# A change to a kernel

A Trainium2 kernel in Tile for eight cores. Each change is traced through the code before it is run; then its result is given, and at the end why.

## The inputs

From the reference program:

~~~python
kernel_name = 'mk_metaformer_d1_conv_nhwc256_r2_977fab'
~~~

The reference program's inputs, by name, type and shape, before any split over the cores:

~~~text
x: bfloat16 [4, 32, 32, 128]
L0_conv_w_offset: bfloat16 [3, 3, 128, 27]
L0_conv_b_offset: bfloat16 [27]
L0_conv_filt: bfloat16 [128, 128, 3, 3]
L0_ffn_gate_w: bfloat16 [128, 8]
L0_ffn_gate_b: bfloat16 [8]
L0_ffn_W1: bfloat16 [8, 128, 256]
L0_ffn_b1: bfloat16 [8, 256]
L0_ffn_W2: bfloat16 [8, 256, 128]
L0_ffn_b2: bfloat16 [8, 128]
~~~

## The kernel

This version passes the check below.

~~~python
import numpy as np
import concourse.bass as bass
from concourse import mybir
F32 = mybir.dt.float32
BF16 = mybir.dt.bfloat16
F16 = mybir.dt.float16
ALU = mybir.AluOpType
ACT = mybir.ActivationFunctionType
CORES = 8
TILES = 4
CHUNKS = 6
E = 8
def input_shard_spec():
    return {"x": (("core_a", "core_b"), None, None, None)}
def kernel(tc, ins, outs):
    nc = tc.nc
    out = outs[0]
    x = ins["x"].rearrange("b h w c -> (b h w) c")
    p = np.arange(128)
    a, w = p // 32, p % 32
    base = np.zeros((128, 27), np.float32)
    base[:, 0:9] = (a + 2)[:, None]
    base[:, 9:18] = w[:, None] + (np.arange(9) % 3)[None, :] - 1
    tie = np.tile(-1e-6 * np.arange(8, dtype=np.float32), (128, 1))
    const_np = np.concatenate(
        [
            np.eye(128, dtype=np.float32),
            base,
            np.tile(np.arange(32, dtype=np.float32), (128, 1)),
            tie,
            a[:, None],
            a[:, None] + 4,
            np.ones((128, 1)),
        ],
        axis=1,
    ).astype(np.float32)
    const_dram = nc.inline_tensor(np.ascontiguousarray(const_np), name="const_tab")
    flags_np = np.zeros((2, 128, 2), np.float32)
    flags_np[0, :, 0] = np.where(p < 64, 1e-6, 3e38)
    flags_np[1, :, 0] = np.where(p < 64, 3e38, 1e-6)
    flags_np[1, :, 1] = 16
    flags_dram = nc.inline_tensor(flags_np.reshape(256, 2), name="flag_tab")
    zeros_dram = nc.inline_tensor(np.zeros((1, 1024), np.float32), name="zero_tab")
    with (
        tc.sbuf_pool(name="cst", bufs=1) as cst,
        tc.sbuf_pool(name="wk", bufs=2) as wk,
        tc.sbuf_pool(name="big", bufs=1) as big,
        tc.psum_pool(name="pA", bufs=2) as pA,
        tc.psum_pool(name="pB", bufs=4) as pB,
        tc.psum_pool(name="pO", bufs=2) as pO,
    ):
        nc.scalar.preload_act_table(ACT.Gelu)
        xg = big.tile([128, 4, 2, 128], BF16, name="xg")
        nc.sync.dma_start(
            out=xg[:].rearrange("p g e c -> p g (e c)"), in_=x.rearrange("(g p e) c -> p g (e c)", p=128, e=2)
        )
        filt = cst.tile([128, 1152], BF16, name="filt")
        nc.sync.dma_start(out=filt[:], in_=ins["L0_conv_filt"].rearrange("f c i j -> f (c i j)"))
        half = nc.sync.partition_id() % 2
        vhalf = nc.vector.partition_id() % 2
        xl = big.tile([128, TILES, 128], BF16, name="xl")
        flags = cst.tile([128, 2], F32, name="flags")
        cf = cst.tile([128, 198], F32, name="cf")
        woff = cst.tile([128, 9, 27], BF16, name="woff")
        boff = cst.tile([128, 27], BF16, name="boff")
        gw = cst.tile([128, 8], BF16, name="gw")
        gbb = cst.tile([128, 8], BF16, name="gbb")
        gwb = cst.tile([128, 8], BF16, name="gwb")
        w1b = cst.tile([128, 8, 256], BF16, name="w1b")
        b2p = cst.tile([128, 128], BF16, name="b2p")
        w1 = cst.tile([128, 8, 256], BF16, name="w1")
        w2 = cst.tile([128, 8, 2, 128], BF16, name="w2")
        warm = cst.tile([128, 512], BF16, name="warm")
        nc.vector.memset(warm[:], 0.5)
        for i in range(10):
            pw = pB.tile([128, 512], F32, name="pw", tag="B")
            nc.tensor.matmul(pw[:], lhsT=warm[:, 0:128], rhs=warm[:], start=True, stop=True)
        def keep_warm(n):
            pw = pA.tile([128, 512], F32, name="pw2", tag="A")
            for _ in range(n):
                nc.tensor.matmul(pw[:], lhsT=warm[:, 0:128], rhs=warm[:], start=True, stop=True)
        nc.scalar.dma_start(out=cf[:], in_=const_dram[:, :])
        nc.sync.dma_start(out=flags[:], in_=flags_dram[bass.ds(half * 128, 128), :])
        nc.sync.dma_start(out=xl[:], in_=x[bass.ds(half * 512, 512), :].rearrange("(j p) c -> p j c", p=128))
        nc.scalar.dma_start(out=woff[:], in_=ins["L0_conv_w_offset"].rearrange("i j c o -> c (i j) o"))
        nc.scalar.dma_start(
            out=boff[:], in_=ins["L0_conv_b_offset"].rearrange("(a o) -> a o", a=1).broadcast_to([128, 27])
        )
        nc.sync.dma_start(out=w1[1:128], in_=ins["L0_ffn_W1"][:, 1:128, :].rearrange("e d h -> d e h"))
        nc.sync.dma_start(
            out=w1b[1:128],
            in_=ins["L0_ffn_W1"][:, 0:1, :].rearrange("e a h -> a e h").broadcast_to([127, 8, 256]),
        )
        nc.sync.dma_start(out=w1[0:1], in_=ins["L0_ffn_b1"].rearrange("(a e) h -> a e h", a=1))
        nc.sync.dma_start(
            out=w1b[0:1].rearrange("a e h -> a (e h)"), in_=zeros_dram[:, :].bitcast(BF16)
        )
        nc.sync.dma_start(out=gw[:], in_=ins["L0_ffn_gate_w"][:, :])
        nc.sync.dma_start(out=gwb[:], in_=ins["L0_ffn_gate_w"][0:1, :].broadcast_to([128, 8]))
        nc.sync.dma_start(
            out=gbb[:], in_=ins["L0_ffn_gate_b"].rearrange("(a o) -> a o", a=1).broadcast_to([128, 8])
        )
        nc.gpsimd.memset(b2p[:], 0.0)
        nc.sync.dma_start(out=b2p[0:8, :], in_=ins["L0_ffn_b2"][:, :])
        nc.sync.dma_start(out=w2[:], in_=ins["L0_ffn_W2"].rearrange("e (k h) d -> h e k d", k=2))
        ident = cst.tile([128, 128], F16, name="ident")
        identb = cst.tile([128, 128], BF16, name="identb")
        basec = cst.tile([128, 27], F32, name="basec")
        mhalf = cst.tile([128, 8], F32, name="mhalf")
        iota = cf[:, 155:187]
        lo_y, hi_y, ones = cf[:, 195:196], cf[:, 196:197], cf[:, 197:198]
        xT = [big.tile([128, CHUNKS * 128], F16, name=f"xT{i}") for i in range(3)]
        xTr = [v[:].rearrange("c (r w) -> c r w", w=32) for v in xT]
        EDGE = {0: slice(31, 32), 2: slice(0, 1)}
        Z = [[big.tile([128, 3, 128], F16, name=f"Z{ki}_{j}") for j in range(5)] for ki in range(3)]
        filtT = cst.tile([128, 9, 128], F16, name="filtT")
        SEQ = [1, 2, 0, 3]
        POS = {t: divmod(i, 2) for i, t in enumerate(SEQ)}
        offA = big.tile([128, TILES, 27], F32, name="offA")
        off = [offA[:, t] for t in range(TILES)]
        mkA = big.tile([128, TILES, 9], F32, name="mkA")
        okA = big.tile([128, TILES, 9], F32, name="okA")
        tres = [big.tile([128, 2, 128], F32, name=f"tres{q}") for q in range(2)]
        far = big.tile([128, TILES, 128], F16, name="far")
        xn2T = [big.tile([128, 2, 128], F16, name=f"xn2T{q}") for q in range(2)]
        xn2s = [big.tile([128, 128], F16, name=f"xn2_{t}") for t in range(TILES)]
        cwp = [big.tile([128, 2, 128], F16, name=f"cwp{q}") for q in range(2)]
        cw3 = big.tile([128, 8], F32, name="cw3")
        w1c = cst.tile([128, 8, 256], F16, name="w1c")
        gwc = cst.tile([128, 8], F16, name="gwc")
        gbt = cst.tile([128, 8], F32, name="gbt")
        nc.gpsimd.memset(mhalf[:], -0.5)
        for kj, col in EDGE.items():
            nc.gpsimd.memset(xTr[kj][:, :, col], 0.0)
        nc.gpsimd.tensor_copy(identb[:], cf[:, 0:128])
        def xgroup(g, e):
            return xg[:, bass.ds(vhalf * 2 + g if g < 2 else 2 - vhalf, 1), e, :].rearrange("p a c -> p (a c)")
        mv = [big.tile([128, 2, 2], F32, name=f"mv{g}") for g in range(3)]
        rs = [big.tile([128, 2], F32, name=f"rs{g}") for g in range(3)]
        xn = [big.tile([128, 2, 128], F16, name=f"xn{g}") for g in range(3)]
        pxs, sts = [None] * 3, [None] * 3
        def ln_stats(g):
            st = wk.tile([128, 2, 6], F32, name="st")
            for i in range(2):
                nc.vector.bn_stats(st[:, i, :], xgroup(g, i))
            sts[g] = st
        def ln_rstd(g):
            for i in range(2):
                nc.vector.bn_aggr(mv[g][:, i, :], sts[g][:, i, :])
            if g < 2:
                nc.vector.tensor_scalar_add(rs[g][:], mv[g][:, :, 1], 1e-6)
            else:
                nc.gpsimd.tensor_tensor(rs[g][:], mv[g][:, :, 1], flags[:, 0:1].to_broadcast([128, 2]), ALU.add)
            nc.gpsimd.tensor_tensor(rs[g][:], rs[g][:], mhalf[:, 0:2], ALU.pow)
        def ln_norm(g):
            for i in range(2):
                nc.vector.tensor_scalar(
                    xn[g][:, i, :], xgroup(g, i), mv[g][:, i, 0:1], rs[g][:, i : i + 1], ALU.subtract, ALU.mult
                )
        def ln_px(g):
            px = pB.tile([128, 2, 128], F16, name="px", tag="B")
            for i in range(2):
                nc.tensor.transpose(px[:, i, :], xn[g][:, i, :], ident[:])
            pxs[g] = px
        def ln_copy(g, copy):
            px = pxs[g]
            def put(kj, at, n, q):
                copy(
                    xT[kj][:, at : at + n].rearrange("c (q e) -> c e q", e=2), px[:, :, q : q + n // 2]
                )
            if g < 2:
                for kj in (0, 2, 1):
                    put(kj, 128 + 256 * g, 256, 0)
                    if kj != 1:
                        nc.gpsimd.memset(xTr[kj][:, 4 + 8 * g : 12 + 8 * g, EDGE[kj]], 0.0)
            else:
                for kj in (0, 2):
                    put(kj, 96, 32, 112)
                    put(kj, 640, 32, 0)
                    nc.gpsimd.memset(xTr[kj][:, 3:21:17, EDGE[kj]], 0.0)
                put(1, 0, 128, 64)
                put(1, 640, 128, 0)
        def filt_transposes():
            fv = filt[:].rearrange("f (c k) -> f k c", k=9)
            for g in range(3):
                pt = pB.tile([128, 3, 128], BF16, name="pt", tag="B")
                for k in range(3):
                    nc.tensor.transpose(pt[:, k, :], fv[:, 3 * g + k, :], identb[:])
                nc.scalar.copy(filtT[:, 3 * g : 3 * g + 3, :], pt[:])
        def make_off(ts):
            n = len(range(TILES)[ts])
            po = pO.tile([128, n, 27], F32, name="po", tag="O")
            for i, t in enumerate(range(TILES)[ts]):
                for k in range(9):
                    ki, kj = divmod(k, 3)
                    r = 4 * t + 3 + ki
                    nc.tensor.matmul(
                        po[:, i, :],
                        lhsT=xT[kj][:, 32 * r + kj - 1 : 32 * r + kj + 127],
                        rhs=woff[:, k, :],
                        start=(k == 0),
                        stop=(k == 8),
                    )
            nc.vector.tensor_tensor(
                offA[:, ts], po[:], basec[:].unsqueeze(1).to_broadcast([128, n, 27]), ALU.add
            )
            nc.scalar.activation(mkA[:, ts], offA[:, ts, 18:27], ACT.Tanh, scale=0.5)
        def near_mask(ts, between=None):
            nc.vector.tensor_scalar(okA[:, ts], offA[:, ts, 0:9], lo_y, None, ALU.is_ge)
            if between:
                between()
            nc.vector.scalar_tensor_tensor(
                okA[:, ts], offA[:, ts, 0:9], hi_y, okA[:, ts], ALU.is_le, ALU.mult
            )
        def make_z(j, ki):
            pz = pB.tile([128, 3, 128], F32, name="pz", tag="B")
            r = 4 * j + 1 + ki
            nc.tensor.matmul(
                pz[:],
                lhsT=xT[1][:, 32 * r : 32 * r + 128],
                rhs=filtT[:, 3 * ki : 3 * ki + 3, :],
                start=True,
                stop=True,
            )
            nc.scalar.copy(Z[ki][j][:], pz[:])
        SLOT = {t: i % 2 for i, t in enumerate(SEQ)}
        dds = [big.tile([128, 9, 40], F32, name=f"dd{i}") for i in range(2)]
        das = [big.tile([128, 9, 40], F16, name=f"da{i}") for i in range(2)]
        mks = [big.tile([128, 2, 9], F16, name=f"mk{i}") for i in range(3)]
        MK = {1: mks[0][:, 0], 2: mks[1][:, 0], 0: mks[2][:, 0], 3: mks[2][:, 1]}
        hhs = [big.tile([128, 9, 40], F16, name=f"hh{i}") for i in range(2)]
        hys = [big.tile([128, 9, 8, 2], F16, name=f"hy{i}") for i in range(2)]
        def hat_dist(t, eng, ks=slice(0, 9)):
            dd, n = dds[SLOT[t]][:, ks], ks.stop - ks.start
            eng.tensor_tensor(
                dd[:, :, 0:32],
                off[t][:, 9:18][:, ks].unsqueeze(2).to_broadcast([128, n, 32]),
                iota.unsqueeze(1).to_broadcast([128, n, 32]),
                ALU.subtract,
            )
            eng.tensor_tensor(
                dd[:, :, 32:40],
                off[t][:, 0:9][:, ks].unsqueeze(2).to_broadcast([128, n, 8]),
                iota[:, 0:8].unsqueeze(1).to_broadcast([128, n, 8]),
                ALU.subtract,
            )
        def hat_abs(t, ks=slice(0, 9)):
            nc.scalar.activation(das[SLOT[t]][:, ks], dds[SLOT[t]][:, ks], ACT.Abs)
        def hat_mask(ts, m):
            n = len(range(TILES)[ts])
            nc.gpsimd.tensor_scalar(mkA[:, ts], mkA[:, ts], 0.5, 0.5, ALU.mult, ALU.add)
            nc.gpsimd.tensor_tensor(mks[m][:, 0:n], mkA[:, ts], okA[:, ts], ALU.mult)
        def hat_values(t, ks=slice(0, 9)):
            nc.vector.tensor_scalar(hhs[SLOT[t]][:, ks], das[SLOT[t]][:, ks], 1.0, -1.0, ALU.min, ALU.add)
        def hat_rows(t, ks=slice(0, 9)):
            hh, hy, n = hhs[SLOT[t]][:, ks], hys[SLOT[t]][:, ks], ks.stop - ks.start
            nc.vector.tensor_tensor(
                hy,
                hh[:, :, 32:40].unsqueeze(3).to_broadcast([128, n, 8, 2]),
                MK[t][:, ks].unsqueeze(2).unsqueeze(3).to_broadcast([128, n, 8, 2]),
                ALU.mult,
            )
        ENDS = slice(0, 4, 3)
        STEPS = [(t, ki) for t in SEQ for ki in range(3)]
        STs, pss, Ss, pcs = {}, {}, {}, {}
        def products(t, ki):
            hh, hy = hhs[SLOT[t]], hys[SLOT[t]]
            ST = wk.tile([128, 3, 8, 16, 2], F16, name="ST", bufs=4)
            ks = slice(3 * ki, 3 * ki + 3)
            nc.vector.tensor_tensor(
                ST[:],
                hy[:, ks].unsqueeze(3).to_broadcast([128, 3, 8, 16, 2]),
                hh[:, ks, 0:32]
                .rearrange("p k (a b) -> p k a b", b=2)
                .unsqueeze(2)
                .to_broadcast([128, 3, 8, 16, 2]),
                ALU.mult,
            )
            STs[t, ki] = ST
        def transposes(t, ki):
            ps = pB.tile([128, 3, 2, 128], F16, name="ps", tag="B")
            for kj in range(3):
                for ch in range(2):
                    nc.tensor.transpose(
                        ps[:, kj, ch, :],
                        STs[t, ki][:, kj, 4 * ch : 4 * ch + 4].rearrange("p a b c -> p (a b c)"),
                        ident[:],
                    )
            s = wk.tile([128, 3, 2, 128], F16, name="S", bufs=4)
            if ki < 2 or t == 1:
                nc.scalar.copy(s[:], ps[:])
            else:
                nc.vector.tensor_copy(s[:], ps[:])
            Ss[t, ki] = s
        def gather(t, ki):
            if ki == 0:
                pcs[t] = pO.tile([128, 128], F32, name="pc", tag="O")
                nc.tensor.matmul(pcs[t][:], lhsT=identb[:], rhs=xl[:, t, :], start=True, stop=False)
            for kj in range(3):
                for ch in range(2):
                    nc.tensor.matmul(
                        pcs[t][:],
                        lhsT=Ss[t, ki][:, kj, ch, :],
                        rhs=Z[ki][t + ch][:, kj, :],
                        start=False,
                        stop=False,
                    )
        ln2 = {}
        def residual(t):
            q, i = POS[t]
            pc = pcs[t]
            nc.tensor.matmul(pc[:], lhsT=ident[:], rhs=far[:, t, :], start=False, stop=True)
            nc.scalar.copy(tres[q][:, i, :], pc[:])
        def ln2_stats(t):
            st2 = wk.tile([128, 6], F32, name="st2")
            mv2 = wk.tile([128, 2], F32, name="mv2")
            nc.vector.bn_stats(st2[:], tres[POS[t][0]][:, POS[t][1], :])
            nc.vector.bn_aggr(mv2[:], st2[:])
            rs2 = wk.tile([128, 1], F32, name="rs2")
            nc.vector.tensor_scalar_add(rs2[:], mv2[:, 1:2], 1e-5)
            nc.gpsimd.tensor_tensor(rs2[:], rs2[:], mhalf[:, 0:1], ALU.pow)
            ln2[t] = (mv2, rs2)
        def ln2_norm(t):
            mv2, rs2 = ln2[t]
            q, i = POS[t]
            tc.keep_in_program_order(
                nc.vector.tensor_scalar(
                    xn2s[t][:, 1:128], tres[q][:, i, 1:128], mv2[:, 0:1], rs2[:], ALU.subtract, ALU.mult
                )
            )
        def ln2_transpose(t):
            q, i = POS[t]
            pt2 = pA.tile([128, 128], F16, name="pt2", tag="A")
            tc.keep_in_program_order(nc.tensor.transpose(pt2[:], xn2s[t][:], ident[:]))
            nc.scalar.copy(xn2T[q][:, i, :], pt2[:])
        lgs, m8s, ths, cwTs, paccs = {}, {}, {}, {}, {}
        def gate_a(t):
            q, i = POS[t]
            pg = pA.tile([128, 8], F32, name="pg", tag="A")
            tc.keep_in_program_order(
                nc.tensor.matmul(pg[:], lhsT=xn2T[q][:, i, :], rhs=gwc[:], start=True, stop=True)
            )
            lg = wk.tile([128, 8], F32, name="lg")
            m8 = wk.tile([128, 8], F32, name="m8")
            z = wk.tile([128, 8], F32, name="z")
            th = wk.tile([128, 8], F32, name="th")
            nc.vector.tensor_tensor(lg[:], pg[:], gbt[:], ALU.add)
            nc.vector.max(m8[:], lg[:])
            nc.vector.tensor_scalar(z[:], lg[:], m8[:, 0:1], None, ALU.subtract)
            nc.scalar.activation(th[:], z[:], ACT.Tanh, scale=0.5)
            lgs[t], m8s[t], ths[t] = lg, m8, th
        def gate_b(t):
            q, i = POS[t]
            lg, m8, th = lgs[t], m8s[t], ths[t]
            den = wk.tile([128, 8], F32, name="den")
            ex = wk.tile([128, 8], F32, name="ex")
            sm = wk.tile([128, 1], F32, name="sm")
            sel = wk.tile([128, 8], F32, name="sel")
            nc.vector.tensor_scalar(den[:], th[:], -1.0, 1.0, ALU.mult, ALU.add)
            nc.vector.reciprocal(den[:], den[:])
            nc.vector.scalar_tensor_tensor(ex[:], th[:], 1.0, den[:], ALU.add, ALU.mult, accum_out=sm[:])
            nc.vector.scalar_tensor_tensor(sel[:], lg[:], m8[:, 1:2], ex[:], ALU.is_ge, ALU.mult)
            nc.vector.reciprocal(sm[:], sm[:])
            nc.vector.tensor_scalar_mul(cwp[q][:, i, 0:8], sel[:], sm[:])
            if t == SEQ[-1]:
                nc.vector.tensor_scalar_mul(cw3[:], sel[:], sm[:])
        def expert_bias(t):
            q, i = POS[t]
            pct = pA.tile([128, 128], F16, name="pct", tag="A")
            nc.tensor.transpose(pct[:], cwp[q][:, i, :], ident[:])
            cwTs[t] = wk.tile([128, 128], F16, name="cwT", bufs=4)
            nc.scalar.copy(cwTs[t][:], pct[:])
        hs, mines = {}, {}
        def ffn_up(t, g):
            ph = pB.tile([128, 2, 2, 128], F32, name="ph", tag="B")
            for j in range(2):
                for kc in range(2):
                    nc.tensor.matmul(
                        ph[:, j, kc, :],
                        lhsT=w1c[:, 2 * g + j, 128 * kc : 128 * kc + 128],
                        rhs=xn2T[POS[t][0]][:, POS[t][1], :],
                        start=True,
                        stop=True,
                    )
            h = wk.tile([128, 2, 2, 128], BF16, name="h", bufs=8)
            nc.scalar.activation(h[:], ph[:], ACT.Gelu)
            hs[t, g] = h
        def ffn_down(t, gs):
            n = 2 * len(gs)
            py = pB.tile([128, n, 128], F32, name="py", tag="B")
            for j in range(n):
                h = hs[t, gs[j // 2]]
                for kc in range(2):
                    nc.tensor.matmul(
                        py[:, j, :],
                        lhsT=h[:, j % 2, kc, :],
                        rhs=w2[:, 2 * gs[0] + j, kc, :],
                        start=(kc == 0),
                        stop=(kc == 1),
                    )
            q, i = POS[t]
            ys = wk.tile([128, n, 128], F16, name="ys", bufs=3)
            nc.vector.tensor_tensor(
                ys[:], py[:], cwp[q][:, i, 2 * gs[0] : 2 * gs[0] + n].unsqueeze(2).to_broadcast([128, n, 128]), ALU.mult
            )
            return ys
        def ffn_bias(t):
            nc.tensor.matmul(paccs[t][:], lhsT=cwTs[t][:], rhs=b2p[:], start=SEQ.index(t) < 2, stop=False)
        def ffn_acc(t, ys, n, last):
            if last is False:
                paccs[t] = pO.tile([128, 128], F32, name="pacc", tag="O")
            for j in range(n):
                nc.tensor.matmul(
                    paccs[t][:], lhsT=ident[:], rhs=ys[:, j, :], start=(j == 0 and last is False), stop=(last is True and j == n - 1)
                )
        def ffn_out(t):
            q, i = POS[t]
            mines[t] = big.tile([128, 128], BF16, name=f"mine{t}")
            return nc.vector.tensor_add(mines[t][:], paccs[t][:], tres[q][:, i, :])
        def ffn_last(t):
            q, i = POS[t]
            mines[t] = big.tile([128, 128], BF16, name=f"mine{t}")
            py = pB.tile([128, 2, 128], F32, name="pyl", tag="B")
            ys = wk.tile([128, 2, 128], F16, name="ysl")
            for j in range(2):
                for kc in range(2):
                    nc.tensor.matmul(
                        py[:, j, :], lhsT=hs[t, 3][:, j, kc, :], rhs=w2[:, 6 + j, kc, :], start=(kc == 0), stop=(kc == 1)
                    )
            for j in range(2):
                nc.scalar.mul(ys[:, j, :], py[:, j, :], cw3[:, 6 + j : 7 + j])
            return ys
        ov = out.rearrange("b h w c -> (b h w) c").rearrange("(r t p) c -> p t r c", r=8, t=TILES, p=128)
        def far_samples():
            bad = big.tile([128, TILES, 9], F32, name="bad")
            nc.vector.tensor_mul(bad[:], mkA[:], okA[:])
            nc.vector.tensor_sub(bad[:], mkA[:], bad[:])
            ya = big.tile([128, TILES, 9], F32, name="ya")
            for t in range(TILES):
                for ki in range(3):
                    nc.vector.tensor_scalar(
                        ya[:, t, 3 * ki : 3 * ki + 3],
                        off[t][:, 3 * ki : 3 * ki + 3],
                        flags[:, 1:2],
                        float(ki - 3 + 4 * t),
                        ALU.add,
                        ALU.add,
                    )
            hxa = big.tile([128, TILES, 9, 32], F16, name="hxa")
            for t in range(TILES):
                dx = wk.tile([128, 9, 32], F32, name="dx")
                nc.vector.tensor_tensor(
                    dx[:],
                    off[t][:, 9:18].unsqueeze(2).to_broadcast([128, 9, 32]),
                    iota.unsqueeze(1).to_broadcast([128, 9, 32]),
                    ALU.subtract,
                )
                nc.vector.scalar_tensor_tensor(dx[:], dx[:], -1.0, dx[:], ALU.mult, ALU.max)
                nc.vector.tensor_scalar(hxa[:, t], dx[:], 1.0, -1.0, ALU.min, ALU.add)
            facc = big.tile([128, TILES, 128], F32, name="facc")
            nc.vector.memset(facc[:], 0.0)
            with tc.For_i(0, 8) as c:
                xc = wk.tile([128, 128], BF16, name="xc")
                nc.sync.dma_start(out=xc[:], in_=x[bass.ds(c * 128, 128), :])
                stc = wk.tile([128, 6], F32, name="stc")
                mvc = wk.tile([128, 2], F32, name="mvc")
                nc.vector.bn_stats(stc[:], xc[:])
                nc.vector.bn_aggr(mvc[:], stc[:])
                rsc = wk.tile([128, 1], F32, name="rsc")
                nc.vector.tensor_scalar_add(rsc[:], mvc[:, 1:2], 1e-6)
                nc.gpsimd.tensor_tensor(rsc[:], rsc[:], mhalf[:, 0:1], ALU.pow)
                nmc = wk.tile([128, 1], F32, name="nmc")
                nc.vector.scalar_tensor_tensor(nmc[:], mvc[:, 0:1], -1.0, rsc[:], ALU.mult, ALU.mult)
                xnc = wk.tile([128, 128], F16, name="xnc")
                nc.vector.tensor_scalar(xnc[:], xc[:], rsc[:], nmc[:], ALU.mult, ALU.add)
                pxc = pA.tile([128, 128], F16, name="pxc", tag="A")
                nc.tensor.transpose(pxc[:], xnc[:], ident[:])
                xcT = wk.tile([128, 128], F16, name="xcT")
                nc.vector.tensor_copy(xcT[:], pxc[:])
                zc = wk.tile([128, 9, 128], F16, name="zc")
                for ki in range(3):
                    pz = pA.tile([128, 3, 128], F32, name="pzc", tag="A")
                    nc.tensor.matmul(
                        pz[:], lhsT=xcT[:], rhs=filtT[:, 3 * ki : 3 * ki + 3, :], start=True, stop=True
                    )
                    nc.vector.tensor_copy(zc[:, 3 * ki : 3 * ki + 3, :], pz[:])
                for t in range(TILES):
                    dy = wk.tile([128, 9, 4], F32, name="dy")
                    nc.vector.tensor_tensor(
                        dy[:],
                        ya[:, t].unsqueeze(2).to_broadcast([128, 9, 4]),
                        iota[:, 0:4].unsqueeze(1).to_broadcast([128, 9, 4]),
                        ALU.subtract,
                    )
                    nc.vector.scalar_tensor_tensor(dy[:], dy[:], -1.0, dy[:], ALU.mult, ALU.max)
                    nc.vector.tensor_scalar(dy[:], dy[:], 1.0, -1.0, ALU.min, ALU.add)
                    hyc = wk.tile([128, 9, 4], F16, name="hyc")
                    nc.vector.tensor_tensor(
                        hyc[:], dy[:], bad[:, t].unsqueeze(2).to_broadcast([128, 9, 4]), ALU.mult
                    )
                    sf = wk.tile([128, 9, 128], F16, name="sf")
                    for ki in range(3):
                        ks = slice(3 * ki, 3 * ki + 3)
                        SF = wk.tile([128, 3, 4, 32], F16, name="SF")
                        nc.vector.tensor_tensor(
                            SF[:],
                            hyc[:, ks].unsqueeze(3).to_broadcast([128, 3, 4, 32]),
                            hxa[:, t, ks].unsqueeze(2).to_broadcast([128, 3, 4, 32]),
                            ALU.mult,
                        )
                        psf = pA.tile([128, 3, 128], F16, name="psf", tag="A")
                        for kj in range(3):
                            nc.tensor.transpose(
                                psf[:, kj, :], SF[:, kj].rearrange("p a b -> p (a b)"), ident[:]
                            )
                        nc.vector.tensor_copy(sf[:, ks], psf[:])
                    pf = pA.tile([128, 128], F32, name="pf", tag="A")
                    for k in range(9):
                        nc.tensor.matmul(
                            pf[:], lhsT=sf[:, k, :], rhs=zc[:, k, :], start=(k == 0), stop=(k == 8)
                        )
                    nc.vector.tensor_add(facc[:, t, :], facc[:, t, :], pf[:])
                nc.vector.tensor_scalar_add(ya[:], ya[:], -4.0)
            nc.vector.tensor_copy(far[:], facc[:])
        def ffn_consts():
            tc.keep_in_program_order(nc.gpsimd.tensor_tensor(gbt[:], cf[:, 187:195], gbb[:], ALU.add))
            tc.keep_in_program_order(nc.gpsimd.tensor_tensor(gwc[:], gw[:], gwb[:], ALU.subtract))
            for t in range(TILES):
                nc.gpsimd.memset(xn2s[t][:, 0:1], 1.0)
            for q in range(2):
                nc.gpsimd.memset(cwp[q][:], 0.0)
        def make_w1c(e, eng):
            tc.keep_in_program_order(
                eng.tensor_tensor(w1c[:, e, :], w1[:, e, :], w1b[:, e, :], ALU.subtract)
            )
        cnt = cst.tile([128, 1], F32, name="cnt")
        near = cst.tile([1, 1], mybir.dt.int32, name="near")
        def count_near():
            pn = pA.tile([1, 1], F32, name="pn", tag="A")
            nc.tensor.matmul(pn[:], lhsT=cnt[:], rhs=ones, start=True, stop=True)
            nc.vector.tensor_copy(near[:], pn[:])
        def step(g):
            t, ki = STEPS[g]
            ahead = g + 1 if g < 3 else g + 2
            if ahead < len(STEPS) and g != 2:
                products(*STEPS[ahead])
            transposes(t, ki)
            if g == 1:
                ln_px(2)
            elif g == 2:
                hat_rows(2)
                make_off(ENDS)
                hat_dist(0, nc.gpsimd)
                hat_dist(3, nc.gpsimd)
                products(*STEPS[3])
            if g:
                gather(*STEPS[g - 1])
            if g == 1:
                ln_copy(2, nc.vector.tensor_copy)
                hat_values(2)
            for zj, zk in {
                0: [(1, 2), (2, 2)],
                1: [(3, 0)],
                2: [(3, 1)],
                3: [(3, 2)],
                4: [(0, 0)],
                5: [(0, 1)],
                6: [(0, 2)],
                7: [(4, 0)],
                8: [(4, 1)],
                9: [(4, 2)],
            }.get(g, []):
                make_z(zj, zk)
            if g == 0:
                ln_norm(2)
                hat_abs(2)
                for e in range(2):
                    make_w1c(e, nc.gpsimd)
            elif g == 2:
                near_mask(ENDS, lambda: products(*STEPS[4]))
                nc.vector.reduce_sum(cnt[:], okA[:].rearrange("p t k -> p (t k)"), axis=mybir.AxisListType.X)
                hat_mask(ENDS, 2)
                hat_abs(0)
                nc.gpsimd.memset(far[:], 0.0)
                for e in range(2, 8):
                    make_w1c(e, nc.gpsimd)
            elif g == 3:
                hat_values(0)
                count_near()
                hat_rows(0)
            elif g == 4:
                hat_abs(3)
            elif g == 5:
                hat_values(3)
                hat_rows(3)
                residual(1)
                ln2_stats(1)
                ffn_consts()
            elif g == 6:
                residual(2)
                ln2_stats(2)
            elif g == 7:
                ln2_norm(1)
            elif g == 8:
                ln2_transpose(1)
                ln2_norm(2)
            elif g == 9:
                residual(0)
                ln2_stats(0)
                gate_a(1)
                ln2_transpose(2)
            elif g == 10:
                gate_b(1)
                gate_a(2)
                ffn_up(1, 0)
            elif g == 11:
                ln2_norm(0)
                ffn_up(1, 1)
                gate_b(2)
        ENG = mybir.EngineType
        early = tc.manual_schedule(engines={ENG.DVE, ENG.Activation, ENG.Pool, ENG.PE})
        early.__enter__()
        ln_stats(0)
        ln_rstd(0)
        ln_stats(1)
        nc.vector.tensor_copy(ident[:], cf[:, 0:128])
        ln_rstd(1)
        nc.gpsimd.tensor_tensor(basec[:], cf[:, 128:155], boff[:], ALU.add)
        ln_norm(0)
        ln_px(0)
        ln_copy(0, nc.scalar.copy)
        ln_stats(2)
        ln_norm(1)
        ln_px(1)
        filt_transposes()
        ln_rstd(2)
        ln_copy(1, nc.vector.tensor_copy)
        make_off(slice(1, 2))
        hat_dist(1, nc.vector, slice(0, 3))
        near_mask(slice(1, 2))
        hat_mask(slice(1, 2), 0)
        hat_abs(1, slice(0, 3))
        make_z(1, 0)
        hat_dist(1, nc.vector, slice(3, 9))
        make_off(slice(2, 3))
        hat_abs(1, slice(3, 9))
        hat_dist(2, nc.gpsimd)
        make_z(2, 0)
        make_z(1, 1)
        make_z(2, 1)
        keep_warm(6)
        hat_values(1, slice(0, 3))
        hat_rows(1, slice(0, 3))
        products(1, 0)
        hat_values(1, slice(3, 9))
        near_mask(slice(2, 3))
        hat_rows(1, slice(3, 9))
        hat_mask(slice(2, 3), 1)
        IF_STEP = 5
        for g in range(12):
            if g == IF_STEP:
                early.__exit__(None, None, None)
                inside = nc.values_load(near[:], min_val=0, max_val=128 * 9 * TILES)
                with tc.If(inside < 128 * 9 * TILES):
                    far_samples()
            step(g)
        gather(*STEPS[11])
        residual(3)
        ln2_stats(3)
        ffn_up(1, 2)
        ln2_transpose(0)
        gate_a(0)
        ffn_up(1, 3)
        ln2_norm(3)
        gate_b(0)
        ln2_transpose(3)
        gate_a(3)
        gate_b(3)
        everys = {t: big.tile([128, CORES, 128], BF16, name=f"every{t}") for t in SEQ}
        with tc.collective(
            replica_groups=[list(range(8))], shared_outs=[everys[t][:] for t in SEQ], sems=TILES
        ) as cc:
            incs = {}
            def receive(k):
                t = SEQ[k]
                cc.wait_inc(cc.sems[k], incs[t], acquire=[everys[t][:]])
                store = nc.sync.dma_start(out=ov[:, t], in_=everys[t][:])
                if k == 2:
                    tc.add_manual_dep(
                        store.ins,
                        last_mine.ins.name,
                        mybir.DependencyInfo(mybir.DependencyClass.Sync, mybir.DependencyReason.DATA),
                        reason="last broadcast first",
                    )
            def share(k):
                t = SEQ[k]
                incs[t] = cc.remote_dma_broadcast_einops(
                    everys[t][:], mines[t][:], remote_sem=cc.sems[k], repeat="R p f -> S p R f"
                )
            for k, t in enumerate(SEQ):
                up = SEQ[k + 1] if k < 3 else None
                paired = k < 2
                ys = ffn_down(t, [0, 1])
                if up is not None:
                    ffn_up(up, 0)
                    ffn_up(up, 1)
                if not paired:
                    ffn_acc(t, ys, 4, False)
                    expert_bias(t)
                    ffn_bias(t)
                yt = ffn_down(t, [2, 3] if k < 3 else [2])
                if up is not None:
                    ffn_up(up, 2)
                    ffn_up(up, 3)
                if paired:
                    nc.vector.tensor_add(yt[:], yt[:], ys[:])
                    expert_bias(t)
                    paccs[t] = pO.tile([128, 128], F32, name="pacc", tag="O")
                    ffn_bias(t)
                if k == 3:
                    ysl = ffn_last(t)
                    ffn_acc(t, yt, 2, None)
                    yt = ysl
                ffn_acc(t, yt, 4 if k < 3 else 2, True)
                last_mine = ffn_out(t)
                if k:
                    receive(k - 1)
                share(k)
            receive(3)
~~~

## The check

Each version is built for the chip and then run in the instruction-level simulator with its race detector on. The run must end, and the outputs must be finite and agree with the reference within bounds. A version can fail by a data race, a semaphore race, a deadlock, NaN or inf, wrong values, a read of memory that it has not written, or a refusal by the build. The simulator fills memory that was never written with NaN and refuses most reads of bytes that still belong to an earlier tile. Tile gives a tile its slot at its first write; tiles of one tag take their slots in the order in which the code first writes them, while other ready work may be reordered; a deadlock over slots is found when the kernel is built. The race detector takes semaphore waits and drains, with what follows from them, as order. Queue order serves between TensorE's matmuls and transposes, except in the row-tile case below; on another engine it does not order a compute instruction's write after an earlier compute instruction's read, whatever the distance. It also counts as data races, when nothing orders them, two engines on one PSUM bank and 32-partition quadrant, reads included; two matmuls from different row tiles of one tiling mode into one bank and quadrant; and two Pool instructions in which different Q7 cores both read or both write the same 16 partitions, the cores being counted from each operand's start partition. A wait on an engine's compute instruction covers its earlier compute instructions. Most reads of SBUF or PSUM bytes last written under another tensor's name are refused, padding included.

## Change 1, to the kernel above

~~~diff
--- before.py
+++ after.py
@@ -430,7 +430,7 @@
             for j in range(2):
                 nc.scalar.mul(ys[:, j, :], py[:, j, :], cw3[:, 6 + j : 7 + j])
             return ys
-        ov = out.rearrange("b h w c -> (b h w) c").rearrange("(r t p) c -> p t r c", r=8, t=TILES, p=128)
+        ov = out.rearrange("b h w c -> (b h w) c").rearrange("(r t p v) c -> t r p (v c)", r=8, t=TILES, v=8)
         def far_samples():
             bad = big.tile([128, TILES, 9], F32, name="bad")
             nc.vector.tensor_mul(bad[:], mkA[:], okA[:])
@@ -676,7 +676,7 @@
         ln2_transpose(3)
         gate_a(3)
         gate_b(3)
-        everys = {t: big.tile([128, CORES, 128], BF16, name=f"every{t}") for t in SEQ}
+        everys = {t: big.tile([128, 8, 128], BF16, name=f"every{t}") for t in SEQ}
         with tc.collective(
             replica_groups=[list(range(8))], shared_outs=[everys[t][:] for t in SEQ], sems=TILES
         ) as cc:
@@ -684,7 +684,7 @@
             def receive(k):
                 t = SEQ[k]
                 cc.wait_inc(cc.sems[k], incs[t], acquire=[everys[t][:]])
-                store = nc.sync.dma_start(out=ov[:, t], in_=everys[t][:])
+                store = nc.sync.dma_start(out=ov[t], in_=everys[t][:].rearrange("(r p) v c -> r p (v c)", r=8))
                 if k == 2:
                     tc.add_manual_dep(
                         store.ins,
@@ -695,7 +695,7 @@
             def share(k):
                 t = SEQ[k]
                 incs[t] = cc.remote_dma_broadcast_einops(
-                    everys[t][:], mines[t][:], remote_sem=cc.sems[k], repeat="R p f -> S p R f"
+                    everys[t][:], mines[t][:], remote_sem=cc.sems[k], repeat="R (p v) f -> S (R p) v f", sizes={"v": 8}
                 )
             for k, t in enumerate(SEQ):
                 up = SEQ[k + 1] if k < 3 else None
~~~

### Trace

1. The hunks, in the diff's order.
 - `ov`: the DRAM view changes from `p t r c` to `t r p (v c)` with v=8.
 - `everys`: `CORES` becomes the literal 8. Shape, dtype, pool and names stay, four tiles of [128, 8, 128] BF16.
 - `receive`: the store takes `ov[t]` and a view `(r p) v c -> r p (v c)` of the same tile.
 - `share`: the broadcast pattern becomes `R (p v) f -> S (R p) v f` with `sizes={"v": 8}`. No semaphore, PSUM bank or tag changes.

2. DRAM view. The output has 8·4·128 = 4096 rows, by the replaced pattern. With r=8, t=4, v=8, the inferred p is 4096/256 = 16. Row = 512r + 128t + 8p + v. `ov[t]` is [8, 16, 1024]; v steps 128 elements and c steps 1 with c=128, so `(v c)` is one run of 1024 elements and the grouping is legal.

3. Broadcast geometry. `mines[t]` is [128, 128], so (p v) = 16·8 and p=16. The destination per receiver is (R p) = 8·16 = 128 partitions, v=8, f=128: exactly the tile. Rank 0 writes partitions 0..15, rank 3 writes 48..63, rank 7 writes 112..127. The ranks do not overlap, and together they fill all 128 partitions × 2048 bytes. No byte of the tile stays unwritten.

4. Do the values land where the reference wants them? Follow rank 3, t=1, source partition 77: p=9, v=5. It arrives at partition 3·16+9 = 57, slot 5. The store reads it as r=3, p=9, v=5 and writes row 1536+128+72+5 = 1741. The old view wrote row 3·512+128+77 = 1741. First trip: rank 0, partition 0 goes to row 128 for t=1 in both. Last: rank 7, t=3, partition 127 goes to partition 127, slot 7, row 3584+384+127 = 4095. The permutation is closed by that equality.

5. Is the SBUF side of the store legal? The Trainium skill's page on DMA warns that an SBUF-side pattern whose later dim steps whole partitions is mis-addressed, since the partition comes from dim 0 only. Here r steps 16 rows and p steps 1 row, so left as written this is such a pattern. But 16 = 16·1: r and p are in natural order and fold into one dim of 128 partitions stepping one row, followed by 1024 elements. The page's example `(k p) f -> p k f` does not fold. Whether the builder folds before lowering is not printed. The view itself names only the tile's own bytes.

6. The same question for the broadcast source: p steps 8 rows and v steps 1 row, which again folds to 128 partitions at one row. The destination is 16 partitions at one row with v and f inside the row, 8·128 elements, no partition step in a later dim. Both sides carry 16384 elements in the same order. The body of `remote_dma_broadcast_einops` is not printed; the einops pattern is its interface, and `sizes` supplies the one length that cannot be inferred. This stays a risk, not a finding.

7. Semaphores. `incs[t]` is the value returned by the broadcast, and `cc.wait_inc(cc.sems[k], incs[t], acquire=[everys[t][:]])` waits on it, so a different increment count would follow into the wait. Each k has its own sem. Order: share(0); receive(0), share(1); receive(1), share(2); receive(2), share(3); receive(3). Every wait follows its own share. The manual dep on `last_mine` still names an instruction made before `receive(2)`. No cycle appears.

8. Races. The remote writes go to disjoint partitions; the store follows the acquire on the entire tile; `ffn_out(t)` writes the entire `mines[t]` before the broadcast reads it. Stores for different t write different 128-row blocks. Nothing here is rewritten afterwards.

9. Transfer shapes. The store's DRAM rows are 2048-byte runs instead of 256, and its slowest DRAM dim is 8. By the Trainium skill's page on DMA that may limit an HWDGE copy to 8 engines, yet the sequencer supplies the remaining increments, so completion still reaches 16. Descriptor counts are small. This affects time only.

10. Weighing: addresses, coverage, waits and ordering all close. The riskiest new access is the store's partition-split view, closed arithmetically by `"(r p) v c -> r p (v c)", r=8` folding back to one row per partition; the split broadcast source is second. If either were lowered unfolded, a refusal or an out-of-tile access would come first. The printed lines show neither, so a pass is forecast with moderate confidence.

Verdict before the run: it passes the check (chance of passing: 60 in 100).

### Result

The version read memory that it had not written, or went out of bounds.

~~~text
concourse.bass_interp.WorkerFailure: Worker process crashed during simulation: 1 (exit code 1), 2 (exit code 1), 4 (exit code 1), 5 (exit code 1), 6 (exit code 1), 7 (exit code 1), 8 (exit code 1)
Worker 1 raised ValueError: every1_1086: access pattern [[16384, 8], [1, 16384]] at element offset 0, with 2-byte elements, spans bytes [0, 32768) of each partition, counted from the tensor's first byte there, but the tensor's bytes there are [0, 2048). On trn2 a run past the end does not wrap into the next partition: it lands on whatever is allocated after the tensor in the same one. Keep the access inside the tensor, or allocate one tensor that covers the whole range
(The other workers' errors are in this exception's `raised`, and on stderr.)
~~~

## Trying a fix

Step 5 names the faulty view, the store's `(r p) v c -> r p (v c)`, but its hoped-for fold to 128 partitions did not happen. One row of `every1` is 8·128 = 1024 elements, 2048 bytes. The view is r at 16·1024 = 16384, count 8; p at 1024, count 16; then 1024 elements. In `ov[t]` p also steps 1024 elements, so p and `(v c)` form one run on both sides. That gives the message's [[16384, 8], [1, 16384]] and its 32768 bytes in a 2048-byte row. The store line set it off. Partitions must be dim 0 alone, one row apart; the output's r and p cannot be one dim, since r steps 512 rows and p 8. Hence one store per r, over 16 partitions. The broadcast source splits partitions too, yet the message does not name `mine1`, and the store waits for that broadcast, so it likely lowers correctly.

~~~diff
--- before.py
+++ after.py
@@ -685,12 +685,15 @@
                 t = SEQ[k]
                 cc.wait_inc(cc.sems[k], incs[t], acquire=[everys[t][:]])
-                store = nc.sync.dma_start(out=ov[t], in_=everys[t][:].rearrange("(r p) v c -> r p (v c)", r=8))
-                if k == 2:
-                    tc.add_manual_dep(
-                        store.ins,
-                        last_mine.ins.name,
-                        mybir.DependencyInfo(mybir.DependencyClass.Sync, mybir.DependencyReason.DATA),
-                        reason="last broadcast first",
-                    )
+                for r in range(8):
+                    store = nc.sync.dma_start(
+                        out=ov[t, r], in_=everys[t][16 * r : 16 * r + 16].rearrange("p v c -> p (v c)")
+                    )
+                    if k == 2:
+                        tc.add_manual_dep(
+                            store.ins,
+                            last_mine.ins.name,
+                            mybir.DependencyInfo(mybir.DependencyClass.Sync, mybir.DependencyReason.DATA),
+                            reason="last broadcast first",
+                        )
             def share(k):
                 t = SEQ[k]
~~~

Each store reads 16 partitions one row apart and 1024 elements within each row, and writes [16, 1024] at row 512r + 128t. Eight of them cover the tile once. The manual dependency is given to all eight stores of k = 2. The new risk is the count, 32 stores in place of 4. The older one weighs more: if the broadcast source is lowered with v inside a partition, values or bounds fail. Chance of passing: 66 in 100.

The patched version passed the check.

The run confirms eight stores of 16 partitions per tile and the unchanged broadcast, in the simulator only, not on a chip. The patch cures the fault and gives up the single store per tile. "Hence one store per r" is more than was shown: this split suffices, but no run shows that it is needed. "One row apart" is the compute engines' rule; for a DMA, dim 0 has only to carry every partition step.

## Why change 1 failed

The deciding rule is on the Trainium skill's DMA page: the partition comes from dim 0 only, and later steps apply inside that partition's row, as measured on trn2. Before the change `ov` had p first and the store took `everys[t][:]` whole, so dim 0 carried all 128 partitions and r and c stayed inside a row. A chip would take wrong SBUF bytes (not run).

The trace in hindsight. Step 5 went wrong. It cited the right rule, then excused the access: "r and p are in natural order and fold into one dim of 128 partitions". That a fold would occur, and would take r with p, was assumed. The fold of p into the run was equally open. Step 2's own row formula, 512r + 128t + 8p + v, shows that on the DRAM side r cannot join p but p can join the run. Left unfolded, the pattern already broke the cited rule, because p steps a partition in a later dim. For the same reason step 5's last sentence, that the view "names only the tile's own bytes", is false: it counts p as a move to another partition, but taken inside the row p leads past its 2048 bytes.

Step 10 repeated the error by calling the view "closed arithmetically".

Step 9 understates the DRAM run: for one r and t, all 128 rows are contiguous, 32768 bytes rather than 2048.

Step 10's second risk, the split broadcast, stands unchanged in the patched version, which passed. The value mapping of step 4 also holds there.

To carry over. When a change splits the partition dim of an SBUF tile inside a `dma_start` view, dim 0 of the pattern as lowered must carry every partition step, with every later dim inside one row (the page exempts a destination walked through a DGE shape register); do not count on a fold to restore that, above all when the DRAM side cannot fold the same pair.
